# A change to a kernel

A Trainium2 kernel in raw Bass. Each change is traced through the code before it is run; then its result is given, and at the end why.

## The inputs

The reference program's inputs, by name, type and shape:

~~~text
x: float32 [32, 128, 2048]
itok_B_1_7: int32 [32]
itok_B_1_14: int32 [32]
L0_cond_weight: float32 [2048, 2048]
L0_cond_bias: float32 [2048]
L0_cond_lora_a_weights: float32 [8, 16, 2048]
L0_cond_lora_b_weights: float32 [8, 2048, 16]
L0_cond_scaling_factors: float32 [8]
L1_cond_weight: float32 [16, 2048, 2048]
~~~

## The kernel

This version passes the check below. Parts that the changes do not touch are left out, as marked.

~~~python
from contextlib import ExitStack
import concourse.bass as bass
from concourse import mybir
F32 = mybir.dt.float32
F32R = mybir.dt.float32r
I32 = mybir.dt.int32
ALU = mybir.AluOpType
P = 128
NB = 32
T = 16
HT = 8
G = 4
NG = 2
NQ = 8
NA = 8
RANK = 16
NW = 16
C1 = 4
PART = (1, 0, 3, 2)
NU = 8
K = 7
NRAW = 8
NS = 6
NOST = 4
IDS = 5 * NB + 3
STEP = 2048.0
WARM = 12
MM = 0.2267
STEP_US = 48 * MM
LEAD = 13.0
X_ROLE = {"b11": (0, 0), "b12": (0, 1), "b21": (1, 0), "b22": (1, 1)}
W_ROLE = {"a11": (0, 0), "a12": (0, 1), "a21": (1, 0), "a22": (1, 1)}
X_PLAIN = (("x", 0, 0), ("x", 1, 0), ("x", 0, 0), ("t", 0), ("x", 1, 1), ("x", 1, 1), ("t", 1))
X_ADDED = {2: (0, 1), 3: (1, 1), 4: (0, 1), 6: (1, 0)}
X_SAVED = {2: 0, 3: 1}
W_PLAIN = (("w", 0, 0), ("w", 0, 1), ("s", 0), ("s", 1), ("s", 2), ("s", 3), ("w", 1, 1))
UNIT = (1, 0, -1, 0, 1, 0, 1)
SLOT = ({"X": 0, "Y": 1, "Q": 2, "Z": 1}, {"X": 2, "Y": 1, "Q": 0, "Z": 1})
TARGET = ("X", "Y", "Q", "X", "X", "Z", "X")
HOME = {"Y": (0, 0), "Z": (0, 1), "X": (1, 0), "Q": (1, 1)}
MADE_OF = ((1, 0), (1, 1), (0, 0))
MADE = (("m1", 1, 0), ("m2", 0, 2), ("m3", 2, 1))
MADE_FROM = 10.0
MADE_EVERY = 12.5
LATE = (("m4", 1, 3),)
LATE_FROM = 2
class Eight:
    t = ("b11", "b21", "b11", "b21", "b12", "b22", "b12", "b22")
    w = ("a11", "a12", "a21", "a22", "a11", "a12", "a21", "a22")
    blk = (None, 0, None, 2, None, 1, None, 3)
    new_t = (0, 1, 4, 5)
    fresh = (0, 2, 4, 6)
    turn = (0, 2, 4, 6)
    first = (1, 3, 5, 7)
    last = {0: 1, 2: 3, 1: 5, 3: 7}
    x_need = ("b11", "b21", "b12", "b22")
    x_done = (("b11", 0), ("b21", 1), ("b12", 4), ("b22", 5))
    w_need = ("a11", "a12", "a21", "a22")
    w_done = (("a11", 4), ("a12", 5), ("a21", 6), ("a22", 7))
class Seven:
    t = ("b11", "b21", "b11", "b11", "b12", "b22", "b21")
    w = ("a11", "a12", "a11", "a21", "a11", "a12", "a22")
    blk = (0, 0, 1, 3, 3, 1, 2)
    new_t = (0, 1, 2, 3, 4, 5, 6)
# ... lines 65 to 69 left out
    x_done = (("b11", 3), ("b12", 4), ("b22", 5), ("b21", 6))
    w_need = ("a21", "a22", "a11", "a12")
    w_done = (("a21", 3), ("a11", 4), ("a12", 5), ("a22", 6))
PLAIN = (0,)
FORM = [Eight if q in PLAIN else Seven for q in range(NG * K)]
STEPS = [(q, i) for q in range(NG * K) for i in range(len(FORM[q].t))]
NSTEP = len(STEPS)
BEGIN = [STEPS.index((q, 0)) for q in range(NG * K)]
TILES = [(role, h) for role in FORM[2].w_need for h in range(2)]
def last_step(q, blk):
    return BEGIN[q] + FORM[q].last[blk]
def evicts(s):
    q, i = STEPS[s]
    return FORM[q].blk[i] is not None
# ... lines 84 to 90 left out
        before = [u for u in range(s) if sets[u] == side]
# ... lines 92 to 107 left out
SETS, X_SLOT, X_STEP, PRIOR_EV, PRIOR_X = place_steps()
def place_tiles(needs, dones):
    slots, freed = [dict(zip(needs[0], range(4)))], [{}]
    for q in range(1, NG * K):
        was = dones[q - 1]
        slots.append({role: slots[-1][old] for role, (old, _) in zip(needs[q], was)})
        freed.append({role: (old, BEGIN[q - 1] + i) for role, (old, i) in zip(needs[q], was)})
    return slots, freed
XS, X_FREED = place_tiles([f.x_need for f in FORM], [f.x_done for f in FORM])
WS, W_FREED = place_tiles([f.w_need for f in FORM], [f.w_done for f in FORM])
# ... lines 118 to 126 left out
    late = {0: {(1, 1): [8, 9], (1, 2): [10], (2, 0): [11], (2, 1): [12], (3, 0): [13], (3, 1): [14], (4, 0): [15]},
            2: {(1, 2): [8], (2, 2): [9], (3, 2): [10], (4, 1): [11], (4, 2): [12], (5, 2): [13], (6, 2): [14],
                (7, 2): [15]}}
# ... lines 130 to 145 left out
def cost_of(b):
    if b[0] == "S":
        return (12 if b[4] == 0 else 6) * MM
    return {"W": 12 * MM, "LA": 2.1, "LB": 0.24}[b[0]]
def program(nc, xt, x1, a0, w0, w1, bt, bias, ids, scal, eye, out):
# ... lines 151 to 157 left out
    end1 = te[at["W", NSTEP - 1, 3]]
    def t_of(s):
        if s < 0:
            return s * STEP_US
        return ts[at["W", s, 0]] if s < NSTEP else end1 + (s - NSTEP) * STEP_US
    def ev_key(s, ot):
        return te[at["W", s, ot if s == NSTEP - 1 else 3]] + 0.4 + 0.1 * ot
    def made_key(p):
        return MADE_FROM + MADE_EVERY * p
    def late_key(p):
        return t_of(BEGIN[2] + LATE_FROM + p) + 5.0
    def s_slot(b):
        return (3 * b[3] + b[4]) % NS
    def yadd_key(q, ot):
        key = te[at["LB", q, ot]] + 0.3
        if q == 0 and ot >= HT:
            key = max(key, end1 + (7.4 if ot < 12 else 17.0) + 0.2 * ot)
        return key
    def first_free(n):
        if n < 4:
            return max(s for s in range(NSTEP) if X_SLOT[s] == n // 2)
        return max(w for w in range(2 * NSTEP) if w % 3 == n - 4) // 2
    splits = []
    for s, (q, i) in enumerate(STEPS):
        for h in range(2):
            key = t_of(s) + (24 * h - 48) * MM + (3.2 if FORM[q] is Seven and (i, h) == (4, 0) else 0.25)
            splits.append((key - (6.0 if s == 0 else 0.0), "W", (s, h)))
        if X_STEP[s] == s:
            for c in range(2):
                splits.append((t_of(s - 1) + 0.2 + 1.6 * c - (6.0 if s == 0 else 0.0), "T", (s, c)))
    weights = [b for b in blocks if b[0] == "S"]
    for n, b in enumerate(weights):
# ... lines 190 to 197 left out
    for q in range(NQ):
        for b in range(G):
            for half in range(2):
                if q == 0 and half == 0:
                    key = te[at["LB", 0, 7]] + 3.2 + 1.2 * b
                elif q == 0:
                    for part in range(2):
                        key = yadd_key(0, 11 + 4 * part) + 1.0 + 1.0 * b
                        splits.append((key, "Y", (0, 1, b, part)))
                    continue
                else:
                    key = te[at["S", q - 1, C1 - 1, 7 if half else 3, 2]] + (1.0 if half else 0.5) + 4.0 * b
                splits.append((key, "Y", (q, half, b, 2)))
        for half in range(2):
            for pair in range(2):
                if q == 0:
                    key = t_of(NSTEP - 2) + 3.0 + pair if half == 0 else te[at["LB", 0, 7]] + 0.3 + 8.3 * pair
                elif half == 0:
                    key = ts[at["S", q - 1, 1, 0, 0]] - 10.0 + 4.0 * pair
# ... lines 217 to 222 left out
    def lo_key(*what):
        return split_key[what] + 1.2
    loads = []
    for q in range(NG * K):
        n = q % K
        for role in X_ROLE:
            for c in range(2):
                if q == 0:
                    key = -30.0 + {"b11": 1.5, "b21": 6.0, "b12": 16.0, "b22": 18.0}[role] + 1.2 * c
                else:
                    key = lo_key("T", X_FREED[q][role][1], c) + 1.5
                loads.append((key, "x", (q, role, c)))
                if n in X_SAVED:
                    loads.append((key + 22.0, "xsave", (q, role, c)))
        for role in W_ROLE:
            for h in range(2):
                if q == 0:
                    key = -30.0 + {"a11": 1.0, "a12": 4.0, "a21": 10.0, "a22": 13.0}[role] + 1.2 * h
                else:
                    key = lo_key("W", W_FREED[q][role][1], h) + 1.5
                loads.append((key, "w", (q, role, h)))
    for p in range(8):
        for i in range(len(MADE_OF)):
            loads.append((made_key(p) - 12.0 + 0.1 * i, "made", (p, i)))
        for n, (_, i, _) in enumerate(MADE):
            loads.append((made_key(p) + 3.0 + 3.0 * n, "keep", (p, i)))
        for i in range(2):
            loads.append((late_key(p) - 12.0 + 0.1 * i, "late", (p, i)))
        for n, (_, i, _) in enumerate(LATE):
            loads.append((late_key(p) + 3.0 + 3.0 * n, "later", (p, i)))
    tile_no = [None] * NRAW
    free_at = []
    for role in ("a21", "a11", "a12", "a22"):
        for h in range(2):
            step = BEGIN[-1] + dict(FORM[-1].w_done)[role]
            free_at.append((WS[NG * K - 1][role] * 2 + h, lo_key("W", step, h) + 1.0, ("W", step, h)))
    free_at = {k: (key, what) for k, key, what in free_at}
    raw_user = {k: what for k, (_, what) in free_at.items()}
    free_at = {k: key for k, (key, _) in free_at.items()}
    raw_of, raw_prior, raw_fill, fills = {}, {}, {}, [0] * NRAW
    for key, kind, index in splits:
        if kind not in ("S", "BS"):
            continue
        what = (kind, *index)
        k = min(free_at, key=lambda i: free_at[i])
        raw_of[what], raw_prior[what] = k, raw_user[k]
        fills[k] += 32 if kind == "BS" else 16
        raw_fill[what] = fills[k]
        loads.append((free_at[k], "raw", what))
        raw_user[k], free_at[k] = what, key + 1.5
    adds, sums = [], []
    for q in range(NG * K):
        n, s0 = q % K, BEGIN[q]
        for role in ("a11", "a22"):
            for h in range(2):
                if UNIT[n]:
                    if q == 0:
                        key = {"a11": -28.0, "a22": 0.0}[role] + 4.0 * h
                    else:
                        key = lo_key("W", W_FREED[q][role][1], h) + 11.0
                    adds.append((key, "unit", (q, role, h)))
        if n in X_ADDED:
            for role in X_ROLE:
                for c in range(2):
                    adds.append((lo_key("T", X_FREED[q][role][1], c) + 10.5, "acc", (q, role, c)))
        if FORM[q] is Eight:
            continue
        for h in range(2):
            adds.append((t_of(s0 - 2 + h) + 0.3, "s1", (q, h)))
            adds.append((t_of(s0 + h) + 0.3, "s2", (q, h)))
            adds.append((t_of(s0 + 2) + 0.3 + 2.5 * h, "s4", (q, h)))
            adds.append((t_of(s0 + 3) + 0.3 + 2.5 * h, "s3", (q, h)))
        for c in range(2):
            sums.append((t_of(s0 - 1) + 6.0 + 0.1 * c, "t3", (q, c)))
            sums.append((t_of(s0 - 1) + 8.3 if c == 0 else t_of(s0) + 6.5, "t2", (q, c)))
            sums.append((t_of(s0) + 8.0 + 0.1 * c, "t4", (q, c)))
            sums.append((t_of(s0 + 1) + 8.0 + 0.1 * c, "t1", (q, c)))
    for g in range(NG):
        q3 = K * g + 3
        z_at = {0: (q3, 3), 1: (q3 + 1, 2), 3: (q3 + 1, 3), 2: (q3 + 1, 4)}
        if FORM[q3] is Eight:
            z_at = {0: (q3, 4), 2: (q3, 6), 1: (q3, 7), 3: (q3 + 1, 2)}
        w_at = {0: (q3 + 2, 2), 2: (q3 + 2, 3), 3: (q3 + 2, 4), 1: (q3 + 3, 2)}
        for blk in range(4):
            for oh in range(2):
                for name, (q, i) in (("z", z_at[blk]), ("w", w_at[blk])):
                    sums.append((t_of(BEGIN[q] + i) + 8.3 + 0.1 * oh, name, (g, blk, oh)))
    for p in range(8):
        for n, (kind, _, _) in enumerate(MADE):
            adds.append((made_key(p) + 3.0 * n, kind, (p,)))
        for n, (kind, _, _) in enumerate(LATE):
            adds.append((late_key(p) + 3.0 * n, kind, (p,)))
    for key, kind, index in splits:
        if kind == "S" and index[2] // 2 == PART[index[1]]:
            adds.append((key - 1.0, "eye", index))
    adds.sort(key=lambda t: (t[0], t[1], t[2]))
    pool_no, count = {}, 0
    for _, kind, index in adds:
        if kind not in ("acc", "more"):
            count += 1
            pool_no[(kind, *index)] = count
    sums.sort()
    sum_no = {(kind, *index): i + 1 for i, (_, kind, index) in enumerate(sums)}
    fast, slow = [], []
    for s, (q, i) in enumerate(STEPS):
        if evicts(s):
            for ot in range(4):
                (fast if q % K in (0, 2) and i in FORM[q].first else slow).append((ev_key(s, ot), s, ot))
# ... lines 331 to 334 left out
    def out_no(q, kc, b):
        return (q * C1 + kc) * G + b
    for g in range(NG):
        for name, n in (("Y", 1), ("Z", 5), ("X", 6), ("Q", 4)):
            for blk in range(4):
# ... lines 340 to 342 left out
                if name == "Z":
                    key = t_of(BEGIN[K * g + 6]) + (3.0 + 5.0 * blk if g == 0 else 1.5 * (0, 2, 3, 1)[blk] - 7.0)
                loads.append((key, "store", (g, name, blk)))
    la_key = ev_key(last_step(NG * K - 2, 2), 3) + 6.0
    for q in range(NQ):
        if q == 0:
            loads += [(la_key + kh, "la", (0, kh)) for kh in range(2)]
            for b in range(G):
                loads.append((la_key + 2.0, "xs", (0, 0, b)))
                loads.append((t_of(BEGIN[-1]) - 3.0, "xs", (0, 1, b)))
                loads.append((t_of(BEGIN[-1] + 3) + 5.0, "y", (0, 0, 2, b)))
                loads.append((ev_key(NSTEP - 2, 3) + 7.0, "y", (0, 1, 0, b)))
                loads.append((ev_key(NSTEP - 1, 3) + 3.0, "y", (0, 1, 1, b)))
        else:
            begin = ts[at["S", q - 1, 0, 0, 0]]
            first = te[at["LA", q - 1, 0]] + 45.0 if q > 1 else te[at["LA", 0, 0]] + 6.0
            second = te[at["LA", q - 1, 1]] + 30.0 if q > 1 else te[at["LA", 0, 1]] + 6.0
            loads.append((first, "la", (q, 0)))
            loads.append((second, "la", (q, 1)))
            for b in range(G):
                if q > 1:
                    loads.append((ts[at["S", q - 2, 2, 0, 0]] + 2.0 + 10.0 * b, "xs", (q, 0, b)))
                    loads.append((te[at["LA", q, 0]] + 0.5 + 5.0 * b, "xs", (q, 1, b)))
                    loads.append((lo_key("Y", q - 1, 0, b, 2) + 1.0 + 4.0 * b, "y", (q, 0, 2, b)))
                else:
                    loads.append((second + 2.0, "xs", (q, 0, b)))
                    loads.append((te[at["LA", q, 0]] + 0.5, "xs", (q, 1, b)))
                    loads.append((begin + 24.0 + 3.0 * b, "y", (q, 0, 2, b)))
                loads.append((begin + 46.0 + 9.0 * b, "y", (q, 1, 2, b)))
        for kc in range(C1):
            for b in range(G):
                end = te[at["S", q, kc, NU - 1, max(0, b - 1)]]
                loads.append((end + 3.0, "out", (q, kc, b)))
    loads.append((1.0, "const", ()))
    loads.sort(key=lambda t: (t[0], t[1], t[2]))
    with ExitStack() as ctx:
        def sem(name):
            return ctx.enter_context(nc.semaphore(name))
        def sb(name, shape, dt=F32, where=ctx):
            return where.enter_context(nc.sbuf_tensor(name, shape, dt))
# ... lines 383 to 390 left out
        with ExitStack() as one:
            acc = sb("acc", [P, 3, 4, 2048], where=one)
            xb = sb("xb", [P, 4, 2, 1024], where=one)
            wb = sb("wb", [P, 4, 2, 1024], where=one)
# ... lines 395 to 405 left out
        raw = wb[:].rearrange("p a b n -> p (a b) n")
        first = acc[:, 1, 1, :]
        wide = first[0:NB, 0:P]
        ids_i = first[0:NB, 128:128 + IDS].bitcast(I32)
# ... lines 410 to 415 left out
        near = first[0:NB, 640:704].rearrange("p (s n) -> p s n", s=2)
        base, pair, key_t = (first[0:NB, c:c + NB + 1] for c in (704, 740, 776))
        below, put, ones = (first[0:NB, c:c + NB] for c in (812, 844, 876))
        rank, odd_i = first[0:NB, 908:909], first[0:NB, 912:912 + NB + 1].bitcast(I32)
        pick = acc[:, 1, 2, 0:NB * NA].rearrange("p (b a) -> p b a", a=NA)
        bank = [ctx.enter_context(nc.psum_tensor(f"acc{i}", [P, 512], F32)) for i in range(8)]
        spare = 4 * (1 - SETS[0])
        acca, order_at = bank[spare + 3], bank[spare + 2]
        s_ids = sem("s_ids")
        s_eye = sem("s_eye")
        s_const = sem("s_const")
        s_ones = sem("s_ones")
        s_key = sem("s_key")
        s_count = sem("s_count")
        s_put = sem("s_put")
        s_order = sem("s_order")
        s_mask = sem("s_mask")
        s_xb = [[sem(f"s_xb{i}_{c}") for c in range(2)] for i in range(4)]
        s_xa = [[sem(f"s_xa{i}_{c}") for c in range(2)] for i in range(4)]
        s_xv = [[sem(f"s_xv{i}_{c}") for c in range(2)] for i in range(4)]
        s_wb = [[sem(f"s_wb{i}_{c}") for c in range(2)] for i in range(4)]
        s_ml = [[sem(f"s_ml{i}_{c}") for c in range(3)] for i in range(2)]
        s_mv = [[sem(f"s_mv{i}_{c}") for c in range(3)] for i in range(2)]
        s_dl = [[sem(f"s_dl{i}_{c}") for c in range(2)] for i in range(2)]
        s_dv = [[sem(f"s_dv{i}_{c}") for c in range(2)] for i in range(2)]
        s_y0 = [[sem(f"s_y0_{i}_{c}") for c in range(4)] for i in range(3)]
        s_pool = sem("s_pool")
        s_sum = sem("s_sum")
        s_hi = sem("s_hi")
        s_lo = sem("s_lo")
        s_mm = sem("s_mm")
        s_copy = sem("s_copy")
        s_ev = sem("s_ev")
        s_raw = [sem(f"s_raw{i}") for i in range(NRAW)]
        s_la = [sem(f"s_la{j}") for j in range(2)]
        s_xs = [sem(f"s_xs{j}") for j in range(2)]
        s_ys = [sem(f"s_ys{j}") for j in range(3)]
        s_low = sem("s_low")
        s_ya = sem("s_ya")
        s_ev1 = sem("s_ev1")
        s_out = [sem(f"s_out{i}") for i in range(NOST)]
        w_sums = nc.dram_tensor("w_sums", (4, 2, 2, 2, P, 1024), F32).ap()
        x_sums = nc.dram_tensor("x_sums", (NG, 2, 2, 2, 2, P, 1024), F32).ap()
        y0 = nc.dram_tensor("y0", (NB, 2, P, 1024), F32).ap()
# ... lines 460 to 470 left out
        def x_tile(q, role, c):
            return xb[:, XS[q][role], c, :]
        def w_tile(q, role, h):
            return wb[:, WS[q][role], h, :]
        def x_ready(eng, q, role, c):
            if (q, role) in added_no:
                eng.wait_ge(s_xa[XS[q][role]][c], added_no[q, role])
            else:
                eng.wait_ge(s_xb[XS[q][role]][c], 16 * (q + 1))
        def x_saved(eng, q, role, c):
            if (q, role) in saved_no:
                eng.wait_ge(s_xv[XS[q][role]][c], saved_no[q, role])
        def w_loaded(eng, q, role, h):
            eng.wait_ge(s_wb[WS[q][role]][h], 16 * (q + 1))
        def w_ready(eng, q, role, h):
            if ("unit", q, role, h) in pool_no:
                eng.wait_ge(s_pool, pool_no["unit", q, role, h])
            else:
                w_loaded(eng, q, role, h)
        def ev_done(eng, s, ot):
            eng.wait_ge(s_copy if (s, ot) in by_copy else s_ev, ev_no[s, ot])
        def blk_view(slot, blk):
            return acc[:, slot, blk, :].rearrange("p (b m) -> p b m", b=G)
        def tile_view(slot, blk, ot):
            return blk_view(slot, blk)[:, :, P * ot:P * ot + P]
        def made_tile(p, i):
            c = (4 * (p % 2) + i) * 1024
            return acc[:, 2].rearrange("p k n -> p (k n)")[:, c:c + 1024]
        def late_tile(p, i):
            return acc[:, 1, 1 + p % 2, 1024 * i:1024 * i + 1024]
        def late_blk(p, i):
            return 1 + p % 2
        def late_loaded(eng, p, i):
            eng.wait_ge(s_dl[p % 2][i], 16 * (p // 2 + 1))
        def late_kept(eng, p, i):
            eng.wait_ge(s_dv[p % 2][i], 16 * (p // 2 + 1))
        def sum_stored(eng, what, role, h):
            p = TILES.index((role, h))
            for _, i, n in MADE:
                if n == what:
                    made_kept(eng, p, i)
            for _, i, n in LATE:
                if n == what:
                    late_kept(eng, p, i)
        def made_loaded(eng, p, i):
            eng.wait_ge(s_ml[p % 2][i], 16 * (p // 2 + 1))
        def made_kept(eng, p, i):
            eng.wait_ge(s_mv[p % 2][i], 16 * (p // 2 + 1))
        def bank_at(s, ot):
            return bank[4 * SETS[s] + ot]
        def by_batch(t):
            return t[:].rearrange("p (b n) -> p b n", b=G)
        def lb_bank(q, ot):
            if ot < 8:
                return ot % 4
            return 4 + (ot % 4 if q else ot % 3)
        def la_bank(q):
            return bank[7] if q else bank[3]
        def acca_of(q, b):
            return la_bank(q)[32 * b:32 * b + 32, P * b:P * b + P]
        def s_bank(kc, b):
            return bank[4 * (kc % 2) + b]
        def x_half(q, kh, b):
            return ystage[:, 1, b, :] if (q, kh) == (0, 1) else xst[:, b, :]
        def load_order(eng, what, q):
            top = (NB, NW, NA, 2)[what]
            lo, hi = (G * q, G * q + G) if what < 3 else (q, q + 1)
            _, values = nc.values_load_multi_w_load_instructions(
                order_i[0:1, what, lo:hi], engines=[eng.engine], min_val=0, max_val=top - 1)
            return values
        def load_flags(eng, what, top):
            _, values = nc.values_load_multi_w_load_instructions(
                order_i[0:1, what, 0:NQ], engines=[eng.engine], min_val=0, max_val=top)
            return values
# ... lines 545 to 564 left out
        for n, (key, kind, index) in enumerate(splits):
# ... lines 566 to 571 left out
        for key, kind, index in sums:
# ... lines 573 to 586 left out
        for n, (_, what, _, index) in enumerate(vector_tasks):
# ... lines 588 to 597 left out
        def _(eng):
            registers = {}
            def order(what, q):
                if (what, q) not in registers:
                    registers.pop((what, q - 3), None)
                    registers[what, q] = load_order(eng, what, q)
                return registers[what, q]
# ... lines 605 to 621 left out
            def save_x(q, role, c):
                k, j = X_ROLE[role]
                x_ready(eng, q, role, c)
                eng.dma_start(x_sums[q // K, X_SAVED[q % K], k, j, c], x_tile(q, role, c))\
                    .then_inc(s_xv[XS[q][role]][c], 16)
            def load_w(q, role, h):
                n = q % K
                if q:
                    eng.wait_ge(s_lo, number["W", W_FREED[q][role][1], h] + 1)
                o, k = W_ROLE[role]
                what = W_PLAIN[n]
                if what[0] == "w":
                    src = w0[2 * what[1] + o, 2 * what[2] + k, h]
                else:
                    if q < K:
                        sum_stored(eng, what[1], role, h)
                    src = w_sums[what[1], o, k, h]
                eng.dma_start(w_tile(q, role, h), src).then_inc(s_wb[WS[q][role]][h], 16)
            def load_made(p, i):
                role, h = TILES[p]
                o, k = W_ROLE[role]
                if p >= 2:
                    eng.wait_ge(s_pool, pool_no[MADE[-1][0], p - 2])
                    if i in [tile for _, tile, _ in MADE]:
                        made_kept(eng, p - 2, i)
                big_o, big_k = MADE_OF[i]
                eng.dma_start(made_tile(p, i), w0[2 * big_o + o, 2 * big_k + k, h]).then_inc(s_ml[p % 2][i], 16)
            def keep_made(p, i):
                role, h = TILES[p]
                o, k = W_ROLE[role]
                for kind, tile, n in MADE:
                    if tile == i:
                        eng.wait_ge(s_pool, pool_no[kind, p])
                        eng.dma_start(w_sums[n, o, k, h], made_tile(p, i)).then_inc(s_mv[p % 2][i], 16)
            def load_late(p, i):
                role, h = TILES[p]
                o, k = W_ROLE[role]
                if p < 2:
                    eng.wait_ge(s_y0[1][late_blk(p, i)], 16)
                else:
                    eng.wait_ge(s_pool, pool_no[LATE[-1][0], p - 2])
                    if i in [tile for _, tile, _ in LATE]:
                        late_kept(eng, p - 2, i)
                if i == 0:
                    sum_stored(eng, 1, role, h)
                    src = w_sums[1, o, k, h]
                else:
                    big_o, big_k = ((0, 1), (0, 0), (1, 0))[i - 1]
                    src = w0[2 * big_o + o, 2 * big_k + k, h]
                eng.dma_start(late_tile(p, i), src).then_inc(s_dl[p % 2][i], 16)
            def keep_late(p, i):
                role, h = TILES[p]
                o, k = W_ROLE[role]
                for kind, tile, n in LATE:
                    if tile == i:
                        eng.wait_ge(s_pool, pool_no[kind, p])
                        eng.dma_start(w_sums[n, o, k, h], late_tile(p, i)).then_inc(s_dv[p % 2][i], 16)
            def store_y0(g, name, blk):
                slot, (big_o, big_j) = SLOT[g][name], HOME[name]
                o, j = blk // 2, blk % 2
                if name == "Q":
                    for oh in range(2):
                        eng.wait_ge(s_sum, sum_no["w", g, blk, oh])
                else:
                    s = last_step(K * g + {"Y": 1, "Z": 5, "X": 6}[name], blk)
                    for ot in range(4):
                        ev_done(eng, s, ot)
                b0 = 16 * g + 4 * (2 * big_j + j)
                dst = y0[b0:b0 + G, big_o, :, 512 * o:512 * o + 512].rearrange("b p n -> p b n")
                eng.dma_start(dst, blk_view(slot, blk)).then_inc(s_y0[slot][blk], 16)
            def y0_stored(slot, blks=range(4)):
                for blk in blks:
                    eng.wait_ge(s_y0[slot][blk], 64 if slot == 1 else 32)
# ... lines 695 to 711 left out
            for key, kind, index in loads:
# ... lines 713 to 715 left out
                if kind == "x":
                    if index[:2] != (0, "b11"):
                        load_x(*index)
                elif kind == "xsave":
                    save_x(*index)
                elif kind == "w":
                    load_w(*index)
                elif kind == "made":
                    load_made(*index)
                elif kind == "keep":
                    keep_made(*index)
                elif kind == "late":
                    load_late(*index)
                elif kind == "later":
                    keep_late(*index)
                elif kind == "store":
                    store_y0(*index)
                elif kind == "raw":
                    load_raw(index)
                elif kind == "la":
                    q, kh = index
                    if q == 0:
                        y0_stored(1)
                    else:
                        eng.wait_ge(s_mm, at["LA", q - 1, kh] + 1)
                    for b in range(G):
                        src = a0[bass.ds(order(2, q)[b], 1), b % 2, kh].rearrange("a p n -> (a p) n")
                        eng.dma_start(la_s[:, kh, b, :], src).then_inc(s_la[kh], 16)
                elif kind == "xs":
                    q, kh, b = index
                    if (q, kh, b) == (0, 1, 0):
# ... lines 747 to 781 left out
        def _(eng):
            eng.memset(tiny[:, 0:1], 0.0).then_inc(s_ones, 1)
            eng.memset(ones, 1.0).then_inc(s_ones, 1)
            eng.wait_ge(s_eye, 16)
            def beside(eng, s):
                if s in before_ev:
                    eng.wait_ge(*before_ev[s])
                eng.wait_ge(s_mm, at["W", s, 3] + 1)
            for key, kind, index in adds:
                if kind == "acc":
                    q, role, c = index
                    k, j = X_ROLE[role]
                    big_k, big_j = X_ADDED[q % K]
                    eng.wait_ge(s_xb[XS[q][role]][c], 16 * (q + 1))
                    eng.dma_start(x_tile(q, role, c), x1[q // K, 2 * big_k + k, 2 * big_j + j, c],
                                  accum_op=ALU.add).then_inc(s_xa[XS[q][role]][c], 16)
                    continue
                if kind == "unit":
                    q, role, h = index
                    w_loaded(eng, q, role, h)
                    v = w_tile(q, role, h).rearrange("p (s n) -> p s n", s=2)[:, :, 256 * h:256 * h + P]
                    ins = eng.tensor_tensor(v, v, eye_s[:], ALU.add if UNIT[q % K] > 0 else ALU.subtract)
                elif kind == "s1":
                    q, h = index
                    beside(eng, BEGIN[q] - 3 + h)
                    w_loaded(eng, q, "a21", h)
                    w_ready(eng, q, "a22", h)
                    a21, a22 = w_tile(q, "a21", h), w_tile(q, "a22", h)
                    ins = eng.tensor_tensor(a21, a21, a22, ALU.add)
                elif kind == "s2":
                    q, h = index
                    beside(eng, BEGIN[q] - 1 + h)
                    eng.wait_ge(s_lo, number["W", BEGIN[q], h] + 1)
                    eng.wait_ge(s_pool, pool_no["s1", q, h])
                    s1, a11 = w_tile(q, "a21", h), w_tile(q, "a11", h)
                    ins = eng.tensor_tensor(a11, s1, a11, ALU.subtract)
                elif kind == "s4":
                    q, h = index
                    beside(eng, BEGIN[q] + 1)
                    eng.wait_ge(s_lo, number["W", BEGIN[q] + 1, h] + 1)
                    eng.wait_ge(s_pool, pool_no["s2", q, h])
                    s2, a12 = w_tile(q, "a11", h), w_tile(q, "a12", h)
                    ins = eng.tensor_tensor(a12, a12, s2, ALU.subtract)
                elif kind == "s3":
                    q, h = index
                    beside(eng, BEGIN[q] + 2)
                    eng.wait_ge(s_lo, number["W", BEGIN[q] + 2, h] + 1)
                    eng.wait_ge(s_pool, pool_no["s4", q, h])
                    s2, a22 = w_tile(q, "a11", h), w_tile(q, "a22", h)
                    ins = eng.tensor_tensor(s2, a22, s2, ALU.subtract)
                elif kind == "m1":
                    p, = index
                    a21, a22 = made_tile(p, 0), made_tile(p, 1)
                    made_loaded(eng, p, 0)
                    made_loaded(eng, p, 1)
                    ins = eng.tensor_tensor(a22, a21, a22, ALU.subtract)
                elif kind == "m2":
                    p, = index
                    a21, a11 = made_tile(p, 0), made_tile(p, 2)
                    made_loaded(eng, p, 2)
                    eng.wait_ge(s_pool, pool_no["m1", p])
                    ins = eng.tensor_tensor(a21, a11, a21, ALU.add)
                elif kind == "m3":
                    p, = index
                    a22, a11 = made_tile(p, 1), made_tile(p, 2)
                    made_loaded(eng, p, 2)
                    eng.wait_ge(s_pool, pool_no["m2", p])
                    ins = eng.tensor_tensor(a11, a11, a22, ALU.add)
                elif kind == "m4":
                    p, = index
                    s1, a12 = late_tile(p, 0), late_tile(p, 1)
                    late_loaded(eng, p, 0)
                    late_loaded(eng, p, 1)
                    ins = eng.tensor_tensor(a12, s1, a12, ALU.subtract)
                else:
                    q, kc, u, j = index
                    what = ("S", q, kc, u, j)
                    eng.wait_ge(s_raw[raw_of[what]], raw_fill[what])
                    t, c = raw[:, raw_of[what], :], 2 * u % 4
                    for s2 in range(2):
                        v = t[:, 512 * s2 + P * (c + s2):512 * s2 + P * (c + s2) + P]
                        ins = eng.tensor_tensor(v, v, eye_s[:, 0], ALU.add)
                ins.then_inc(s_pool, 1)
        @block.scalar
        def _(eng):
# ... lines 867 to 870 left out
            for key, what, n, index in scalar_tasks:
                if what == "ev1":
# ... lines 873 to 876 left out
                    eng.copy(ost[:, n % NOST, :], s_bank(kc, b)[:]).then_inc(s_ev1, 1)
                    continue
                if what == "ev":
                    s, ot = index
# ... lines 881 to 885 left out
                    elif k == 2:
                        for p in (6, 7):
                            eng.wait_ge(s_pool, pool_no[MADE[-1][0], p])
                            for _, tile, _ in MADE:
                                made_kept(eng, p, tile)
                    eng.wait_ge(s_mm, at["W", s, ot] + 1)
                    eng.copy(tile_view(slot, blk, ot), by_batch(bank_at(s, ot))).then_inc(s_copy, 1)
                    continue
                kind = splits[n][1]
                if kind == "W":
# ... lines 896 to 899 left out
                    else:
                        eng.wait_ge(s_pool, pool_no[("s2", "s1", "s3", "s4")[i - 2], q, h])
                    tile = 2 * s + h - 3
                    if tile >= 0:
# ... lines 904 to 939 left out
                else:
                    q, kc, u, j = index
                    what = ("S", q, kc, u, j)
                    if ("eye", q, kc, u, j) in pool_no:
                        eng.wait_ge(s_pool, pool_no["eye", q, kc, u, j])
                    else:
                        eng.wait_ge(s_raw[raw_of[what]], raw_fill[what])
# ... lines 947 to 954 left out
        def _(eng):
# ... lines 956 to 960 left out
            eng.scalar_tensor_tensor(out=base, in0=row_f, scalar=float(NB), in1=index_row,
                                     op0=ALU.mult, op1=ALU.add).then_inc(s_key, 1)
            eng.wait_ge(s_count, 1)
            before, after = (acca[0:NB, c:c + NB + 1] for c in (0, NB + 1))
# ... lines 965 to 968 left out
            eng.scalar_tensor_tensor(out=pair, in0=odd_i, scalar=STEP, in1=after,
                                     op0=ALU.mult, op1=ALU.add).then_inc(s_key, 1)
            eng.wait_ge(s_key, 6)
            eng.scalar_tensor_tensor(out=key_t, in0=pair, scalar=STEP, in1=base,
                                     op0=ALU.min, op1=ALU.subtract).then_inc(s_key, 1)
            eng.wait_ge(s_key, 7)
            eng.tensor_scalar(below, key_t[:, 0:NB], key_t[:, NB:NB + 1], 0.0, ALU.is_gt, ALU.add, accum_out=rank)\
                .then_inc(s_key, 1)
            eng.wait_ge(s_key, 8)
            eng.tensor_scalar(put, places, rank[:, 0:1], None, ALU.is_equal).then_inc(s_key, 1)
            eng.tensor_copy(wide, id7_col.to_broadcast([NB, P])).then_inc(s_key, 1)
            for key, what, n, index in vector_tasks:
                if what == "order":
# ... lines 982 to 989 left out
                    eng.tensor_tensor(order_i[:, 3, 0:NQ], quads[:, :, 2], quads[:, :, 3], ALU.not_equal)\
                        .then_inc(s_order, 1)
                    continue
                if what == "mask":
                    eng.wait_ge(s_const, 32)
# ... lines 995 to 1000 left out
                    eng.wait_ge(s_mask, 2)
                    eng.tensor_reduce(mask[:], pick, mybir.AxisListType.X, ALU.add).then_inc(s_mask, 1)
                    eng.wait_ge(s_mask, 3)
                    continue
                if what in ("t1", "t2", "t3", "t4"):
                    q, c = index
# ... lines 1007 to 1012 left out
                    elif what == "t2":
                        eng.wait_ge(s_lo, number["T", BEGIN[q], c] + 1)
                        eng.wait_ge(s_sum, sum_no["t3", q, c])
                        x_saved(eng, q, "b11", c)
                        ins = eng.tensor_tensor(b11, b11, b12, ALU.add)
                    elif what == "t4":
                        eng.wait_ge(s_lo, number["T", BEGIN[q] + 1, c] + 1)
                        eng.wait_ge(s_sum, sum_no["t2", q, c])
                        x_saved(eng, q, "b21", c)
                        ins = eng.tensor_tensor(b21, b21, b11, ALU.subtract)
                    else:
                        eng.wait_ge(s_lo, number["T", BEGIN[q] + 2, c] + 1)
                        eng.wait_ge(s_sum, sum_no["t4", q, c])
                        ins = eng.tensor_tensor(b11, b22, b11, ALU.subtract)
                    ins.then_inc(s_sum, 1)
                    continue
                if what in ("z", "w"):
                    g, blk, oh = index
                    cols = slice(256 * oh, 256 * oh + 256)
                    x, q, z = (blk_view(SLOT[g][name], blk)[:, :, cols] for name in ("X", "Q", "Z"))
                    s = last_step(K * g + (3 if what == "z" else 4), blk)
                    ev_done(eng, s, 2 * oh + 1)
                    if what == "z":
                        for ot in (2 * oh, 2 * oh + 1):
                            ev_done(eng, last_step(K * g + 2, blk), ot)
                        eng.wait_ge(s_y0[1][blk], 16 * (2 * g + 1))
                        if g == 0:
                            for p in (6, 7):
                                for _, tile, _ in LATE:
                                    if late_blk(p, tile) == blk:
                                        late_kept(eng, p, tile)
                                if any(late_blk(p, i) == blk for i in range(2)):
                                    eng.wait_ge(s_pool, pool_no[LATE[-1][0], p])
                        eng.tensor_tensor(z, x, q, ALU.add).then_inc(s_sum, 1)
                    else:
                        eng.wait_ge(s_sum, sum_no["z", g, blk, oh])
                        eng.tensor_tensor(q, x, q, ALU.add).then_inc(s_sum, 1)
                    continue
                if what == "low":
                    q, = index
                    eng.wait_ge(s_mm, at["LA", q, 1] + 1)
                    if q:
                        eng.wait_ge(s_mm, at["LB", q - 1, T - 1] + 1)
# ... lines 1056 to 1067 left out
                    ins.then_inc(s_low, 1)
                    continue
                if what == "yadd":
                    q, ot = index
# ... lines 1072 to 1078 left out
                    eng.scalar_tensor_tensor(out=v, in0=by_batch(bank[lb_bank(q, ot)]), scalar=bias_s[:, ot:ot + 1],
                                             in1=v, op0=ALU.add, op1=ALU.add).then_inc(s_ya, 1)
                    continue
                if what == "ev":
                    s, ot = index
# ... lines 1084 to 1101 left out
                    else:
                        ev_done(eng, BEGIN[q] + {1: 0, 4: 3, 5: 2}[i], ot)
                    eng.wait_ge(s_mm, at["W", s, ot] + 1)
                    got = by_batch(bank_at(s, ot))
# ... lines 1106 to 1254 left out
def kernel(x, itok_B_1_7, itok_B_1_14, L0_cond_weight, L0_cond_bias, L0_cond_lora_a_weights,
# ... lines 1256 to 1271 left out
    arrays = {
# ... lines 1273 to 1280 left out
        "ids": c(np.hstack([np.tile(id14, (NB, 1)), id14[:, None], np.tile(at, (NB, 1)), at[:, None],
                            np.asarray(itok_B_1_7)[:, None], at[:, None] < at, STEP * (at[:, None] > at),
                            np.tile(places, (NB, 1))]).astype(np.int32)),
        "scal": c(np.broadcast_to(np.concatenate([np.asarray(L0_cond_scaling_factors), np.arange(NA)])
                                  .astype(np.float32), (P, 2 * NA))),
        "eye": np.tile(np.eye(P, dtype=np.float32), (1, 2)),
    }
    nc = bacc.Bacc("TRN2", target_bir_lowering=False, num_devices=1, dynamic_dma_scratch_size=1024)
    aps = {name: nc.dram_tensor(name, a.shape, mybir.dt.from_np(a.dtype), kind="ExternalInput").ap()
           for name, a in arrays.items()}
    o = nc.dram_tensor("out", (NB, P, T * P), F32, kind="ExternalOutput").ap()
# ... lines 1292 to 1295 left out
~~~

## The check

Each version is built for the chip and then run in the instruction-level simulator with its race detector on. The run must end, and the outputs must be finite and agree with the reference within bounds. A version can fail by a data race, a semaphore race, a deadlock, NaN or inf, wrong values, a read of memory that it has not written, or a refusal by the build. The simulator fills memory that was never written with NaN and refuses most reads of bytes that still belong to an earlier tile.

## Change 1, to the kernel above

~~~diff
--- before.py
+++ after.py
@@ -39,9 +39,9 @@
 TARGET = ("X", "Y", "Q", "X", "X", "Z", "X")
 HOME = {"Y": (0, 0), "Z": (0, 1), "X": (1, 0), "Q": (1, 1)}
 MADE_OF = ((1, 0), (1, 1), (0, 0))
-MADE = (("m1", 1, 0), ("m2", 0, 2), ("m3", 2, 1))
+MADE = (("m1", 1, 0), ("m3", 2, 1))
 MADE_FROM = 10.0
-MADE_EVERY = 12.5
+MADE_EVERY = 11.5
 LATE = (("m4", 1, 3),)
 LATE_FROM = 2
 class Eight:
@@ -250,6 +250,7 @@
             loads.append((late_key(p) - 12.0 + 0.1 * i, "late", (p, i)))
         for n, (_, i, _) in enumerate(LATE):
             loads.append((late_key(p) + 3.0 + 3.0 * n, "later", (p, i)))
+        loads.append((t_of(BEGIN[2] + 1) + 5.0 * p, "base", (p,)))
     tile_no = [None] * NRAW
     free_at = []
     for role in ("a21", "a11", "a12", "a22"):
@@ -312,6 +313,7 @@
             adds.append((made_key(p) + 3.0 * n, kind, (p,)))
         for n, (kind, _, _) in enumerate(LATE):
             adds.append((late_key(p) + 3.0 * n, kind, (p,)))
+        adds.append((t_of(BEGIN[2] + 4) + 7.0 + 10.0 * p, "more", (p,)))
     for key, kind, index in splits:
         if kind == "S" and index[2] // 2 == PART[index[1]]:
             adds.append((key - 1.0, "eye", index))
@@ -438,6 +440,8 @@
         s_mv = [[sem(f"s_mv{i}_{c}") for c in range(3)] for i in range(2)]
         s_dl = [[sem(f"s_dl{i}_{c}") for c in range(2)] for i in range(2)]
         s_dv = [[sem(f"s_dv{i}_{c}") for c in range(2)] for i in range(2)]
+        s_base = sem("s_base")
+        s_more = sem("s_more")
         s_y0 = [[sem(f"s_y0_{i}_{c}") for c in range(4)] for i in range(3)]
         s_pool = sem("s_pool")
         s_sum = sem("s_sum")
@@ -512,6 +516,8 @@
             for _, i, n in LATE:
                 if n == what:
                     late_kept(eng, p, i)
+            if what == 2:
+                eng.wait_ge(s_more, 16 * (p + 1))
         def made_loaded(eng, p, i):
             eng.wait_ge(s_ml[p % 2][i], 16 * (p // 2 + 1))
         def made_kept(eng, p, i):
@@ -676,6 +682,10 @@
                     if tile == i:
                         eng.wait_ge(s_pool, pool_no[kind, p])
                         eng.dma_start(w_sums[n, o, k, h], late_tile(p, i)).then_inc(s_dv[p % 2][i], 16)
+            def base_sum(p):
+                role, h = TILES[p]
+                o, k = W_ROLE[role]
+                eng.dma_start(w_sums[2, o, k, h], w0[o, k, h]).then_inc(s_base, 16)
             def store_y0(g, name, blk):
                 slot, (big_o, big_j) = SLOT[g][name], HOME[name]
                 o, j = blk // 2, blk % 2
@@ -728,6 +738,8 @@
                     load_late(*index)
                 elif kind == "later":
                     keep_late(*index)
+                elif kind == "base":
+                    base_sum(*index)
                 elif kind == "store":
                     store_y0(*index)
                 elif kind == "raw":
@@ -796,6 +808,14 @@
                     eng.dma_start(x_tile(q, role, c), x1[q // K, 2 * big_k + k, 2 * big_j + j, c],
                                   accum_op=ALU.add).then_inc(s_xa[XS[q][role]][c], 16)
                     continue
+                if kind == "more":
+                    p, = index
+                    role, h = TILES[p]
+                    o, k = W_ROLE[role]
+                    eng.wait_ge(s_base, 128)
+                    eng.dma_start(w_sums[2, o, k, h], w0[2 + o, k, h], accum_op=ALU.add,
+                                  max_dma_last_dim=4096).then_inc(s_more, 16)
+                    continue
                 if kind == "unit":
                     q, role, h = index
                     w_loaded(eng, q, role, h)
@@ -835,17 +855,11 @@
                     made_loaded(eng, p, 0)
                     made_loaded(eng, p, 1)
                     ins = eng.tensor_tensor(a22, a21, a22, ALU.subtract)
-                elif kind == "m2":
-                    p, = index
-                    a21, a11 = made_tile(p, 0), made_tile(p, 2)
-                    made_loaded(eng, p, 2)
-                    eng.wait_ge(s_pool, pool_no["m1", p])
-                    ins = eng.tensor_tensor(a21, a11, a21, ALU.add)
                 elif kind == "m3":
                     p, = index
                     a22, a11 = made_tile(p, 1), made_tile(p, 2)
                     made_loaded(eng, p, 2)
-                    eng.wait_ge(s_pool, pool_no["m2", p])
+                    eng.wait_ge(s_pool, pool_no["m1", p])
                     ins = eng.tensor_tensor(a11, a11, a22, ALU.add)
                 elif kind == "m4":
                     p, = index
~~~

### Trace

1. Hunks in order.
 - Constants: `MADE` drops `("m2", 0, 2)`; `MADE_EVERY` goes from 12.5 to 11.5.
 - Loads: eight `"base"` entries, p = 0..7, at `t_of(BEGIN[2] + 1) + 5.0 * p`.
 - Adds: eight `"more"` entries at `t_of(BEGIN[2] + 4) + 7.0 + 10.0 * p`.
 - Semaphores: one `s_base` and one `s_more`.
 - `sum_stored`: for `what == 2` it waits `s_more >= 16 * (p + 1)`.
 - `base_sum` and its dispatch: DRAM copy `w0[o, k, h]` into `w_sums[2, o, k, h]`.
 - Pool list: an accumulating DMA of `w0[2 + o, k, h]` onto the same bytes; the `m2` branch goes; `m3` waits for `m1`.

2. Does the new sum have the old value? `m2` computed `tensor_tensor(a21, a11, a21, ALU.add)`. Tile 0 came from `MADE_OF[0] = (1, 0)`, so `w0[2 + o, k, h]`; tile 2 came from `(0, 0)`, so `w0[o, k, h]`. The base copies the second and the accumulate adds the first. Destination index 2 was `m2`'s n. Values are the same.

3. Which waits left with `m2`? It waited for `made_loaded(p, 2)` and for `m1`. `m3` has its own `made_loaded(eng, p, 2)` and now waits directly for `m1`, the writer of its operand tile 1. `m1` only reads tile 0. The count in `pool_no` is rebuilt from `adds`, and the `more` kind is excluded by `if kind not in ("acc", "more")`, matching the `continue` that skips `ins.then_inc(s_pool, 1)`. The Pool counts stay aligned.

4. Is tile 0 reused safely? `load_made` for p = 2 waits `pool_no[MADE[-1][0], 0]`, which is still `m3` of p = 0. `m3` waited for `m1`, so the read of tile 0 is over. Tile 0 is no longer stored, and `if i in [tile for _, tile, _ in MADE]` skips its `made_kept`. Tiles 1 and 2 are stored once per p, so `s_mv[p % 2][i]` reaches 16, 32, 48, 64 for p//2 = 0..3, as its waits ask. The eviction wait for p = 6, 7 also uses `m3` and the stored tiles. This part closes.

5. Do the shortened keys break an order? `made_key(7)` becomes 10 + 80.5 = 90.5. `m3` moves to `made_key + 3`; its keep has n = 1 and goes to `made_key + 6`, still later. The load for p is at `made_key(p) - 12`; `m3` of p - 2 is at `made_key(p) - 23 + 3 = made_key(p) - 20`, earlier. The engines' lists remain consistent by key.

6. Can the wait for `s_base >= 128` deadlock? `base_sum` has no wait. Its last key is `t_of(BEGIN[2] + 1) + 35`. `STEP_US = 48 * 0.2267 = 10.88`, so the first `more` is near `t_of(BEGIN[2] + 1) + 32.6 + 7 = +39.6`. All eight bases stand before that. Printed loads ahead of them that wait on Pool, such as `keep_made` and `keep_late`, wait on ops with smaller keys than their own. No cycle appears in the printed lines.

7. Is the base write ordered before the accumulate? Eight copies post 16 each: 8 × 16 = 128, and every `more` waits for the whole 128. No intermediate value is used, so whichever copy ends first, all have landed. The accumulates touch eight different (o, k, h) slices, so none overlaps another.

8. Is the accumulating DMA legal? It is issued from the Pool list, where `acc` also uses `accum_op=ALU.add`; the Trainium skill's DMA page ties accumulation to the GpSimd queue. Both sides are fp32, so no cast. What `max_dma_last_dim=4096` does inside the builder is not on the page; the Trainium skill does not say. No verdict rests on it.

9. Who waits on `s_more`? `W_PLAIN[4] = ("s", 2)`, so `load_w` at q = 4 calls `sum_stored(eng, 2, role, h)`; q = 11 is skipped by `if q < K`. `TILES` follows `FORM[2].w_need = ("a21", "a22", "a11", "a12")`, so p = 0 is (a21, 0), p = 1 is (a21, 1), p = 7 is (a12, 1). The thresholds are 16, 32, ..., 128. `LATE` and `MADE` have no n = 2, so this wait alone guards the read of `w_sums[2, o, k, h]`.

10. Are several `more` transfers in flight at once? For p = 0 Pool waits `s_base >= 128` and issues. For p = 1 the same wait is already met, so it issues with nothing between that waits on `s_more`. The same holds at p = 4 and p = 7. Other Pool entries fall between by key, but the printed ones wait on `s_pool`, `s_mm`, `s_lo`, `s_wb`, the made and late loads, or `s_raw`, never on transfer p of `more`. The first Pool op that depends on a q = 4 load is `s1` at `t_of(BEGIN[4] - 2)`. With seven steps per Seven form that is 12 steps after `BEGIN[2]`; the last `more` is at 4 + 77 / 10.88 = 11.1 steps. All eight are issued before that dependence could hold Pool back.

11. Does `s_more >= 16` then mean that transfer 0 landed? The Trainium skill's DMA page says each transfer's sixteen increments come from engines that finish independently, and that with two transfers sharing a semaphore a wait for 16·(k+1) can pass before transfer k has fully landed, since later transfers' early increments fill the count. Here engines that are ahead on a later transfer can supply the increments missing from an earlier one. At p = 3 the threshold 64 might likewise be met partly by p = 4 or p = 5. p = 7, at 128, is exact. The page denies FIFO completion per issuing engine.

12. Does the spacing rescue it? The keys are 10 us apart and a 512 KiB transfer is shorter than that, but keys only sort the list; they put no wait between issues. Load p = 0 for q = 4 waits for the split at `BEGIN[3] + 3`, ten steps after `BEGIN[2]`, by when p = 0 would probably have ended. That is likely timing.

13. Contrast with the other partial counts: `s_ml[p % 2][i]`, `s_mv`, `s_dl` and `s_wb[slot][h]` give each slot its own semaphore, and a slot's next transfer waits for the previous user. `s_more` is the one here with eight unserialised transfers and seven intermediate thresholds.

14. Weighing: values, tile reuse, Pool counts, the base order and key order hold. The fault is a threshold below 128 on `s_more`, which different increments can meet. It stands on every schedule as a property of the waits, even where the data happen to have landed. The resulting unordered DRAM read of `w_sums[2]` is the same fault's consequence; the wait itself should be what is reported. The forecast is a semaphore race, with the doubt that the detector may credit one queue's transfers with completing in order.

Verdict before the run: it fails with a semaphore race (chance of passing: 27 in 100).

### Result

The version failed with a semaphore race.

~~~text
SemaphoreRace: SP (I-447) waits for semaphore $162 s_more >= 112, which can be met by Pool (I-10208) (incremented it to 112) and also by Pool (I-10217) (incremented it to 128): on hardware the wait may pass after either.
~~~

## Trying a fix

Step 11 found this fault. `s_more >= 112` is the SP wait for p = 6; Pool I-10208 raises the count to 112 and I-10217, p = 7, to 128. Nothing orders the p = 7 transfer after p = 6. Each transfer must be issued only once its predecessor's full count has arrived.

~~~diff
--- before.py
+++ after.py
@@ -814,4 +814,6 @@
                     o, k = W_ROLE[role]
                     eng.wait_ge(s_base, 128)
+                    if p:
+                        eng.wait_ge(s_more, 16 * p)
                     eng.dma_start(w_sums[2, o, k, h], w0[2 + o, k, h], accum_op=ALU.add,
                                   max_dma_last_dim=4096).then_inc(s_more, 16)
~~~

Each accumulate now follows the increments of all earlier ones, so 16 to 112 are exact. Pool waits only for transfers already issued, which adds no cycle. Raising SP's waits to 128 instead could deadlock: an `acc` for q = 4 stands before `more` p = 7 and needs an x load behind SP's wait. No semaphore is added. A data race that this message hid remains the main doubt. Chance of passing: 88 in 100.

The patched version passed the check.

The run confirms that the wait before each reissue closes the reported fault, and no data race showed behind it; the patched version was not run on a chip. The patch cures the fault: each partial count now belongs to transfers that have finished. It gives up the overlap among the eight accumulates, and Pool's later work queues behind each wait. A semaphore for each transfer would avoid that. The deadlock named for raising the waits to 128 was not run, and it rests in part on left-out lines: the body of `load_x` and some of the lines that set the keys are not printed.

## Why change 1 failed

The rule that decides the case: a wait below the total of several in-flight DMAs is sound only if each increment it does not count is ordered after the wait or after the increments it does count. The Trainium skill's DMA page gives the ground: two in-flight transfers sharing a semaphore can fill each other's count. Before the change, `m2`'s stores used `s_mv[p % 2][0]`, and `made_kept(eng, p - 2, i)` held each reuse back.

By that page a chip could be harmed: the load could read `w_sums[2]` before tile 6's addition has landed (not run).

The trace in hindsight. The forecast was right. Steps 10 and 11 decided it, by the missing wait between the transfers and by the partial thresholds.

Step 10 has a false aside: "The first Pool op that depends on a q = 4 load is `s1`". `s1` itself waits, through `w_ready`, for the `unit` add on q = 4's a22, and that add waits for the load. The `acc` entries of q = 4 also wait on `s_xb`, which step 10's list of waits omits. So step 10's "All eight are issued before that dependence could hold Pool back" fails too: at 10.88 us a step, the first `acc` of q = 4 has a key near 110 us after `BEGIN[2]`, ahead of the last `more` near 120 us. In the failing version none of these Pool waits is on `s_more`, and the x load behind that `acc` stands before SP's wait for 112, so transfer 7 is still held neither behind transfer 6 nor behind that wait, and the finding stands.

The result settles step 14's doubt: the checker does not credit these transfers with ordered completion. The patched version supplies that order by a wait. Step 12's timing guess remains untested.

To carry over. When several DMAs that no wait separates increment one semaphore, check every wait below the final total: a later transfer can fill the count, so either give each in-flight transfer that is waited on singly its own semaphore, or order each later one after the wait that does not count it, or after the full count of those before it.
